# A change to a kernel

A Trainium2 kernel in raw Bass. Each change is traced through the code before it is run; then its result is given, and at the end why.

## The inputs

The reference program's inputs, by name, type and shape:

~~~text
L0_attn_x: float32 [4, 1024, 128]
L0_attn_wq: float32 [128, 128]
L0_attn_bq: float32 [128]
L0_attn_wk: float32 [128, 128]
L0_attn_bk: float32 [128]
L0_attn_wv: float32 [128, 128]
L0_attn_bv: float32 [128]
L0_attn_wo: float32 [128, 128]
L0_attn_bo: float32 [128]
L0_ffn_W1: float32 [128, 512]
L0_ffn_b1: float32 [512]
L0_ffn_W2: float32 [512, 128]
L0_ffn_b2: float32 [128]
L1_attn_W_Q: float32 [128, 1024]
L1_attn_W_K: float32 [128, 1024]
L1_attn_W_V: float32 [128, 1024]
L1_attn_gn_weight: float32 [128]
L1_attn_gn_bias: float32 [128]
L1_ffn_cn_w1: float32 [128, 128]
L1_ffn_cn_b1: float32 [128]
L1_ffn_cn_w2: float32 [128, 64]
L1_ffn_cn_b2: float32 [64]
L1_ffn_cn_w3: float32 [64, 32]
L1_ffn_cn_b3: float32 [32]
L1_ffn_cn_w4: float32 [32, 1]
L1_ffn_cn_b4: float32 [1]
L1_ffn_gc_w1: float32 [128, 64]
L1_ffn_gc_b1: float32 [64]
L1_ffn_gc_w2: float32 [64, 32]
L1_ffn_gc_b2: float32 [32]
L1_ffn_gc_w3: float32 [32, 1]
L1_ffn_gc_b3: float32 [1]
L1_ffn_adaptive_range: float32 [1]
~~~

## The kernel

This version passes the check below. Parts that the changes do not touch are left out, as marked.

~~~python
from contextlib import ExitStack
import numpy as np
import concourse.bass as bass
from concourse import mybir
F32 = mybir.dt.float32
BF16 = mybir.dt.bfloat16
ALU = mybir.AluOpType
ACT = mybir.ActivationFunctionType
AX = mybir.AxisListType
BATCH, SEQ, DIM = 4, 1024, 128
TOKENS = BATCH * SEQ
P = 128
N = 512
CPT = N // P
TILES = TOKENS // N
CHUNKS = TOKENS // P
CPB = SEQ // P
EPS = 1e-5
START = 1
HEADS, HD = 16, 8
GH = 4
GROUPS = HEADS // GH
PARTS = 3
# ... lines 24 to 33 left out
GN = 16
GW = DIM // GN
BASE_COUPLING = 0.1
CYCLES = 3
class Count:
    def __init__(self, base=0):
        self.base, self.n = base, 0
    def next(self):
        self.n += 1
        return self.base + self.n
def wait_apart(engine, sem, value, passed):
    engine.wait_ge(sem, value)
    engine.sem_inc(passed, 1)
# ... lines 47 to 54 left out
        at = PARTS * i * HD
# ... lines 56 to 60 left out
        def sb(name, shape, dt=F32):
            return ctx.enter_context(nc.sbuf_tensor(name, shape, dt))
        def sem(name):
            return ctx.enter_context(nc.semaphore(name))
        ps = ctx.enter_context(nc.psum_tensor("a_ps", [P, 5, N], F32))
        w = sb("a_w", [P, 5, P])
        bias = sb("a_bias", [P, 4])
# ... lines 68 to 89 left out
        passed = sem("a_passed")
        block = ctx.enter_context(nc.Block())
# ... lines 92 to 121 left out
        def _(pool):
            for primed in (*angled, v_read, *(s for pair in parts_stored for s in pair), *vals_stored):
                pool.sem_inc(primed, START)
            nc.gpsimd.memset(vals[:], 1.0).then_inc(ones_set, 1)
            nc.gpsimd.memset(held["k"][:].bitcast(F32), TWO_ONES).then_inc(rows_set, 1)
            with pool.Fori(0, TILES // 2) as i:
                for k in range(2):
                    for z in range(2):
                        pool.wait_ge(angled[z], START + i * 2 + k + 1)
                        nc.gpsimd.tensor_tensor(turned[:, z], cos_part[:, z], sin_part[:, z],
                                                ALU.add).then_inc(turned_ready[z], 1)
                    for z in range(2):
                        pool.wait_ge(mid_ready[z], i * 2 + k + 1)
                        nc.gpsimd.tensor_tensor(parts[:, z, k, 2], rest[:, z], parts[:, z, k, 1],
                                                ALU.subtract).then_inc(low_ready[z], 1)
# ... lines 137 to 156 left out
        def _(pe):
            pe.wait_ge(consts_loaded, 6 * 16)
            with pe.Fori(0, TILES // 2) as i:
                for k in range(2):
                    pe.wait_ge(x_loaded[k], i * 16 + 16)
                    for z in range(2):
                        pe.wait_ge(angled[z], START + i * 2 + k)
                        nc.tensor.matmul(ps[:, 2 * z], w[:, 2 * z], xt[:, k], start=True, stop=True)
                        nc.tensor.matmul(ps[:, 2 * z + 1], w[:, 2 * z + 1], xt[:, k],
                                         start=True, stop=True).then_inc(projected[z], 1)
                    pe.wait_ge(v_read, START + i * 2 + k)
                    for c in range(CPT):
                        last = nc.tensor.matmul(ps[:, 4, c * P:(c + 1) * P], xt[:, k, c * P:(c + 1) * P], w[:, 4],
                                                start=True, stop=True)
                    last.then_inc(v_projected, 1)
# ... lines 172 to 194 left out
def attend(nc, io, scr, held):
    LEAD = 5
    QBLOCKS = SEQ // P
    HALVES = SEQ // N
    PER_HEAD = QBLOCKS * HALVES
# ... lines 200 to 205 left out
    SPLIT_STEPS = 4
    STORES = GH * 2 * 16
    with ExitStack() as ctx:
        def sb(name, shape, dt=F32):
            return ctx.enter_context(nc.sbuf_tensor(name, shape, dt))
        def sem(name):
            return ctx.enter_context(nc.semaphore(name))
        max_ps = ctx.enter_context(nc.psum_tensor("b_max_ps", [P, BANKS, N], F32))
        score_ps = ctx.enter_context(nc.psum_tensor("b_score_ps", [P, BANKS, N], F32))
        out_ps = ctx.enter_context(nc.psum_tensor("b_out_ps", [P, HALVES, N], F32))
        q, k_, v, identf = held["q"], held["k"], held["v"], held["ident"]
        ident = sb("b_ident", [P, P], BF16)
        sums = sb("b_sums", [P, (BATCH - 1) * SEQ * HEADS // P])
# ... lines 219 to 230 left out
        chain = sem("b_chain")
# ... lines 232 to 235 left out
        out_read = sem("b_out_read")
        outs_stored = [sem(f"b_outs_stored{g}") for g in range(2)]
        passed = sem("b_passed")
        block = ctx.enter_context(nc.Block())
# ... lines 240 to 256 left out
        def _(sp):
# ... lines 258 to 261 left out
            def batch(b, last):
# ... lines 263 to 266 left out
                for j in range(GROUPS):
# ... lines 268 to 273 left out
                    at = tokens(b)
# ... lines 275 to 288 left out
        def _(pool):
            for primed in (probs_used, *outs_stored, probs_ready, *operands_loaded):
                pool.sem_inc(primed, START)
            def move_shift(count, j):
                wait_apart(pool, max_read, count, passed)
                for h in range(GH):
                    pool.dma_start(q[MAX_ROWS:SHIFT_ROWS, j, h], shift_t[PARTS * h:PARTS * (h + 1), j % 2]).then_inc(shift_loaded[j], 16)
            for n, (kind, a, _) in enumerate(items(0, LEAD)):
                if kind == "turn":
                    move_shift(n + 1, a)
            def batch(b, last):
                for n, (kind, a, _) in enumerate(items(LEAD, last)):
                    if kind == "turn":
                        move_shift(b * ITEMS + LEAD_ITEMS + n + 1, a)
            with pool.Fori(0, BATCH - 1) as b:
                batch(b, HEADS + LEAD)
            batch(BATCH - 1, HEADS)
            for j in range(GROUPS):
                pool.wait_ge(shift_loaded[j], BATCH * GH * 16)
        @block.scalar
        def _(act):
            def read_out(b, j):
                for half in range(HALVES):
                    step = PER_HEAD - HALVES + half
# ... lines 313 to 315 left out
            with act.Fori(0, BATCH) as b:
                for j in range(GROUPS):
                    for step in range(PER_HEAD):
                        for h in range(GH):
# ... lines 320 to 322 left out
                            nc.scalar.activation(probs[:, n % PROBS], score_ps[:, n % BANKS], ACT.Exp,
                                                 scale=float(1.0 / np.sqrt(np.float32(HD)))).then_inc(probs_ready, 1)
# ... lines 325 to 328 left out
        def _(dve):
# ... lines 330 to 332 left out
            def split(group, read, splits):
                chained = Count(splits * SPLIT_STEPS)
# ... lines 335 to 361 left out
            def batch(b, last):
                read_items(items(LEAD, last), b * ITEMS + LEAD_ITEMS, b * GROUPS + 1)
# ... lines 364 to 369 left out
        def _(pe):
# ... lines 371 to 393 left out
            def apply(b, j, step):
                kb, half = step // HALVES, step % HALVES
                if kb == 0:
                    pe.wait_ge(out_read, b * (GROUPS * HALVES) + j * HALVES + half + 1)
                for h in range(GH):
                    n = (j * PER_HEAD + step) * GH + h
                    pe.wait_ge(probs_ready, START + b * TILES_B + n + 1)
                    nc.tensor.matmul(out_ps[32 * h:32 * h + VW, half], v[:, j, kb, h * VW:(h + 1) * VW],
                                     probs[:, n % PROBS], start=(kb == 0), stop=(kb == QBLOCKS - 1)).then_inc(probs_used, 1)
            def batch(b, last):
# ... lines 404 to 434 left out
        last = dve.bn_stats(stats[:, c], y[:, c])
# ... lines 436 to 438 left out
        last = dve.bn_aggr(mean_var[:, c], stats[:, c])
# ... lines 440 to 444 left out
        last = dve.tensor_scalar(out(c), y[:, c:c + 1], mean_var[:, c, 0:1], inverse[:, c:c + 1],
                                 ALU.subtract, ALU.mult)
    last.then_inc(done, 1)
def project_out_and_ffn(nc, io, scr, held):
    FB = INTER // P
    with ExitStack() as ctx:
        def sb(name, shape, dt=F32):
            return ctx.enter_context(nc.sbuf_tensor(name, shape, dt))
        def sem(name):
            return ctx.enter_context(nc.semaphore(name))
# ... lines 455 to 459 left out
        x2b, x2t, gb = held["x2b"], held["x2T"], held["gn_b"]
        sums, eps = sb("c_sums", [P, HEADS * SEQ // P]), sb("c_eps", [P, 1])
# ... lines 462 to 466 left out
        stats = [sb(f"c_stats{s}", [P, CPT, 6]) for s in range(2)]
        mean_var = [sb(f"c_mean_var{s}", [P, CPT, 2]) for s in range(2)]
        deviation = [sb(f"c_deviation{s}", [P, CPT]) for s in range(2)]
        inverse = [sb(f"c_inverse{s}", [P, CPT]) for s in range(2)]
        eps_set = sem("c_eps_set")
# ... lines 472 to 476 left out
        chain = [sem(f"c_chain{s}") for s in range(2)]
        stats_ready = [sem(f"c_stats_ready{s}") for s in range(2)]
        deviation_ready = [sem(f"c_deviation_ready{s}") for s in range(2)]
# ... lines 480 to 484 left out
        passed = sem("c_passed")
        block = ctx.enter_context(nc.Block())
# ... lines 487 to 489 left out
        def _(sp):
            late = slice((BATCH - 1) * SEQ, TOKENS)
            sp.dma_start(sums[:], scr["z"][:, late].rearrange("h (a t) -> h a t", a=P // HEADS)).then_inc(sums_loaded, 16)
            def load(t, k):
                if not (isinstance(t, int) and t < 2):
                    wait_apart(sp, xb_ready, t - 1, passed)
                sp.dma_start(o[:, k], scr["o"][:, tile(t)]).then_inc(tile_loaded[k], 16)
                sp.dma_start(rz[:, k], scr["rz"][:, tile(t)].unsqueeze(1).broadcast_to([HEADS, HD, N])).then_inc(tile_loaded[k], 16)
                sp.dma_start(x[:, k], io["x"][tile(t)].rearrange("(c p) d -> p c d", p=P)).then_inc(tile_loaded[k], 16)
            for t in range(2):
                load(t, t)
            sp.wait_ge(sums_inverted, 1)
            sp.dma_start(scr["rz"][:, late].rearrange("h (a t) -> h a t", a=P // HEADS), sums[:]).then_inc(inverses_stored, 16)
            sp.wait_ge(inverses_stored, 16)
            with sp.Fori(1, TILES // 2) as i:
                for k in range(2):
                    load(i * 2 + k, k)
        @block.gpsimd
        def _(pool):
# ... lines 509 to 511 left out
            def scale(t, k, i):
# ... lines 513 to 516 left out
                nc.gpsimd.tensor_tensor(xb[:, k], x[:, k], bo[:], ALU.add).then_inc(xb_ready, 1)
            def residual(t, k):
                pool.wait_ge(normed[0], START + t + 1)
                if not (isinstance(t, int) and t < 2):
                    pool.wait_ge(y_read[1], START + t - 1)
                nc.gpsimd.tensor_tensor(x1b[:, k], x1[:, k], b2[:], ALU.add).then_inc(x1b_ready, 1)
            def keep_x2(t, k):
                pool.wait_ge(normed[1], START + t + 1)
                at = slice(t * CPT, (t + 1) * CPT) if isinstance(t, int) else bass.ds(t * CPT, CPT)
                nc.gpsimd.tensor_tensor(x2b[:, at], x2[:, k], gb[:].unsqueeze(1).broadcast_to([P, CPT, DIM]), ALU.add).then_inc(x2_kept, 1)
# ... lines 527 to 545 left out
        def _(act):
            act.wait_ge(eps_set, 1)
            def root(s, t):
                act.wait_ge(stats_ready[s], t + 1)
                nc.scalar.activation(deviation[s][:], mean_var[s][:, :, 1], ACT.Sqrt, bias=eps[:, 0:1]).then_inc(deviation_ready[s], 1)
            def read_turn1(t, k):
                act.wait_ge(turned[0], t + 1)
                nc.scalar.activation(x1t[:, k], turn1_ps[:], ACT.Copy).then_inc(x1t_ready, 1)
            def read_turn2(t):
                act.wait_ge(turned[1], t + 1)
                nc.scalar.activation(x2t[:, tile(t)], turn2_ps[:], ACT.Copy).then_inc(x2t_ready, 1)
            def relu(t, f):
                act.wait_ge(h_done, t * FB + f + 1)
                act.wait_ge(y_done, t)
                nc.scalar.activation(h[:, f], h_ps[:, f], ACT.Relu, bias=b1[:, f:f + 1]).then_inc(h_ready, 1)
            def step(t, k, first=False, last=False):
                relu(t, 0)
                if not first:
                    root(1, t - 1)
                relu(t, 1)
                if not last:
                    root(0, t + 1)
                for f in range(2, FB):
                    relu(t, f)
                if not last:
                    read_turn1(t + 1, 1 - k)
                if not first:
                    read_turn2(t - 1)
# ... lines 574 to 583 left out
        def _(pe):
# ... lines 585 to 597 left out
            def step(t, k, first=False, last=False):
# ... lines 599 to 624 left out
        def _(dve):
            dve.wait_ge(sums_loaded, 16)
            nc.vector.reciprocal(sums[:], sums[:]).then_inc(sums_inverted, 1)
            def start(s, t, k, nth):
# ... lines 629 to 631 left out
                if not (isinstance(t, int) and t == 0):
                    dve.wait_ge(normed[s], START + t)
                nc.vector.tensor_tensor(y[:], (wo_ps, y_ps)[s][:].rearrange("p (c d) -> p c d", c=CPT),
                                        (xb, x1b)[s][:, k], ALU.add).then_inc(y_read[s], 1)
                dve.wait_ge(y_read[s], START + t + 1)
                norm_stats(nc.vector, y, stats[s], mean_var[s], chain[0], Count(nth), stats_ready[s], passed)
            def finish(s, t, k, nth):
                dve.wait_ge(deviation_ready[s], t + 1)
                if s and not (isinstance(t, int) and t < 2):
                    dve.wait_ge(x2_kept, START + t - 1)
                norm_apply(nc.vector, (y1, y2)[s], lambda c: (x1, x2)[s][:, k, c:c + 1], deviation[s][:], inverse[s][:], mean_var[s],
                           chain[1], Count(nth), normed[s])
            def step(t, k, first=False, last=False):
                if not first:
                    start(1, t - 1, 1 - k, 2 * t)
                if not last:
                    start(0, t + 1, 1 - k, 1 if first else 2 * t + 1)
                    finish(0, t + 1, 1 - k, 1 if first else 2 * t)
                if not first:
                    finish(1, t - 1, 1 - k, 2 * t if last else 2 * t + 1)
            start(0, 0, 0, 0)
            finish(0, 0, 0, 0)
            step(0, 0, first=True)
            with dve.Fori(0, TILES // 2 - 1) as i:
                step(i * 2 + 1, 1)
                step(i * 2 + 2, 0)
# ... lines 658 to 664 stand in the diff
    ITEMS = ("a", "q", "k", "fq", "v", "fk", "g")
    BANKS = len(ITEMS)
    UPDATES = HALVES * (CPB - 1)
    with ExitStack() as ctx:
        def sb(name, shape, dt=F32):
            return ctx.enter_context(nc.sbuf_tensor(name, shape, dt))
        def sem(name):
            return ctx.enter_context(nc.semaphore(name))
        ps = ctx.enter_context(nc.psum_tensor("d_ps", [P, BANKS, HB, DIM], F32))
        out_ps = ctx.enter_context(nc.psum_tensor("d_out_ps", [P, N], F32))
        w, cos, sin, ident, mask, decay, keep = (held[n] for n in ("wqkv", "cos1", "sin1", "ident", "mask", "decay", "keep"))
        x2t = held["x2T"]
        xt = sb("d_xt", [P, 2, P])
        by_cos, by_sin = sb("d_by_cos", [P, 2, RHEADS, ROPE_DIM]), sb("d_by_sin", [P, 2, RHEADS, ROPE_DIM])
        rotated = sb("d_rotated", [P, 2, RHEADS, ROPE_DIM])
        qkv = sb("d_qkv", [P, 3, 2, RHEADS, DIM])
        qd = sb("d_qd", [P, RHEADS, DIM])
# ... lines 682 to 687 stand in the diff
        rotated_ready = [sem(f"d_rotated_ready{z}") for z in range(2)]
        passed_by = [sem(f"d_passed_by{z}") for z in range(2)]
        silu_done = [sem(f"d_silu_done{z}") for z in range(2)]
        v_ready = sem("d_v_ready")
        qd_ready = sem("d_qd_ready")
# ... lines 693 to 698 stand in the diff
        def tokens(b, c):
            at = b * SEQ + (CPB - 1 - c) * P
# ... lines 701 to 710 stand in the diff
                pool.sem_inc(primed, START)
            even, odd = slice(0, ROPE_DIM // 2), slice(ROPE_DIM // 2, ROPE_DIM)
            def rotate(n):
                for z in range(2):
                    pool.wait_ge(roped[z], n * HALVES + HALVES)
                    nc.gpsimd.tensor_tensor(rotated[:, z, :, even], by_cos[:, z, :, even], by_sin[:, z, :, odd], ALU.add)
                    nc.gpsimd.tensor_tensor(rotated[:, z, :, odd], by_cos[:, z, :, odd], by_sin[:, z, :, even],
# ... lines 718 to 733 stand in the diff
                for half in range(HALVES):
                    act.wait_ge(roped[z], n * HALVES + half + 1)
                    nc.scalar.activation(qkv[:, z, k, heads(half), ROPE_DIM:], bank("qk"[z], half)[:, :, ROPE_DIM:],
                                         ACT.Silu).then_inc(passed_by[z], 1)
                act.wait_ge(rotated_ready[z], n + 1)
                nc.scalar.activation(qkv[:, z, k, :, 0:ROPE_DIM], rotated[:, z], ACT.Silu).then_inc(silu_done[z], 1)
            def read_flip(n, z):
                for half in range(HALVES):
                    act.wait_ge(made[("fq", "fk")[z]], n * HALVES + half + 1)
                    nc.scalar.activation(qkt[:, z, heads(half)], bank(("fq", "fk")[z], half), ACT.Copy).then_inc(flip_read[z], 1)
            def read_v(n, k):
# ... lines 745 to 751 stand in the diff
                    if ahead:
# ... lines 753 to 771 stand in the diff
            def rope(n, c, z):
                for half in range(HALVES):
                    dve.wait_ge(made["qk"[z]], n * HALVES + half + 1)
                    src = bank("qk"[z], half)[:, :, 0:ROPE_DIM]
                    angles = [t[:, c:c + 1].broadcast_to([P, HB, ROPE_DIM]) for t in (cos, sin)]
                    nc.vector.tensor_tensor(by_cos[:, z, heads(half)], src, angles[0], ALU.mult)
                    nc.vector.tensor_tensor(by_sin[:, z, heads(half)], src, angles[1], ALU.mult).then_inc(roped[z], 1)
            def decay_q(n, k):
                dve.wait_ge(silu_done[0], n + 1)
                nc.vector.tensor_scalar(qd[:], qkv[:, 0, k], decay[:, 0:1], None, ALU.mult).then_inc(qd_ready, 1)
# ... lines 782 to 791 stand in the diff
                                                ALU.mult).then_inc(a_masked, 1)
                    if ahead:
                        for z in range(2):
                            rope(n + 1, (c + 1) % CPB, z)
                    for half in range(HALVES if c < CPB - 1 else 0):
                        dve.wait_ge(made["g"], b * UPDATES + (c * HALVES + half + 1))
                        dve.wait_ge(state_ready, b * UPDATES + (1 + c * HALVES))
                        flat = state[:, heads(half)].rearrange("p h v -> p (h v)")
                        nc.vector.scalar_tensor_tensor(out=flat, in0=flat, scalar=keep[:, c:c + 1],
                                                       in1=bank("g", half).rearrange("p h v -> p (h v)"),
# ... lines 802 to 808 stand in the diff
                for half in range(HALVES):
                    if kind == "q" and not (isinstance(n, int) and n == 0):
                        pe.wait_ge(v_ready, n * HALVES)
                    nc.tensor.matmul(bank(kind, half).rearrange("p h v -> p (h v)"), xt[:, k],
                                     w[:, "qkv".index(kind), half * N:(half + 1) * N], start=True, stop=True).then_inc(made[kind], 1)
# ... lines 814 to 835 left out
            def batch(b, last):
                for c in range(CPB):
                    n, k = b * CPB + c, c % 2
                    ahead = not (last and c == CPB - 1)
# ... lines 840 to 843 left out
                    pe.wait_ge(out_read, START + n)
                    if c:
                        pe.wait_ge(state_ready, b * UPDATES + (1 + c * HALVES))
                        for h in range(RHEADS):
                            nc.tensor.matmul(out_ps[:, 0:P], qkt[:, 1, h], state[:, h], start=(h == 0), stop=False)
# ... lines 849 to 851 left out
                    for h in range(RHEADS):
                        prod = nc.tensor.matmul(out_ps[:, 0:P], am[:, h], qkv[:, 2, k, h],
# ... lines 854 to 859 left out
                    if c < CPB - 1:
                        pe.wait_ge(qd_ready, b * (CPB - 1) + (c + 1))
                        for half in range(HALVES):
                            if half and ahead:
                                pe.wait_ge(flip_read[0], n * HALVES + (HALVES + 1))
# ... lines 865 to 952 stand in the diff
        def sb(name, shape, dt=F32):
            return ctx.enter_context(nc.sbuf_tensor(name, shape, dt))
        def sem(name):
            return ctx.enter_context(nc.semaphore(name))
        def psum(name, shape):
            return ctx.enter_context(nc.psum_tensor(name, shape, F32))
        turn_ps, l1_ps, l2_ps = psum("f_turn_ps", [P, 2, N]), psum("f_l1_ps", [P, 2, N]), psum("f_l2_ps", [P, 2, N])
        l3_ps, l4_ps = psum("f_l3_ps", [P, N]), psum("f_l4_ps", [P, N])
        ident, mean, sign, cb, w1, w2, w3, w4 = (held[n] for n in ("ident", "mean", "sign", "cb", "cw1", "cw2", "cw3", "cw4"))
        gw1, gw2, gw3, gb1, gb2 = (held[n] for n in ("gw1", "gw2", "gw3", "gb1", "gb2"))
        half_b = sb("f_half_b", [P, 2])
        ranges = sb("f_ranges", [P, 2])
        ctx_sb, g1s, g2s, tanh_g = sb("f_ctx", [P, BATCH]), sb("f_g1s", [64, BATCH]), sb("f_g2s", [32, BATCH]), sb("f_tanh_g", [P, BATCH])
        by_batch, base = sb("f_by_batch", [P, BATCH]), sb("f_base", [P, SETS, CPT, 4])
# ... lines 967 to 971 left out
        chain, base_ready = sem("f_chain"), sem("f_base_ready")
# ... lines 973 to 976 left out
        passed = sem("f_passed")
        block = ctx.enter_context(nc.Block())
        def groups(t):
            return t.rearrange("p c (g w) -> p c g w", g=4)
        @block.gpsimd
        def _(pool):
            for primed in (updated, turn_read, g1_ready, g2_ready, g3_ready, tanh_ready, l1_done):
                pool.sem_inc(primed, START)
            with pool.Fori(0, CYCLES) as cycle:
                for s in range(SETS):
                    pool.wait_ge(signed_ready, cycle * SETS + s + 1)
                    old = groups(xc[:, s * 16:(s + 1) * 16])
                    nc.gpsimd.tensor_tensor(twisted[:, :, 2:4], old[:, :, 0:2],
                                            signed[:].rearrange("p q c g -> p (q c) g")[:, :, 2:4].unsqueeze(3).broadcast_to([P, 16, 2, 32]),
                                            ALU.mult).then_inc(twist_ready, 1)
        @block.scalar
        def _(act):
            act.wait_ge(small_ready, 1)
            act.wait_ge(global_done, 1)
            nc.scalar.activation(g1s[:], l1_ps[0:64, 0, 0:BATCH], ACT.Gelu, bias=gb1[:, 0:1]).then_inc(global_read, 1)
            act.wait_ge(global_done, 2)
            nc.scalar.activation(g2s[:], l2_ps[0:32, 0, 0:BATCH], ACT.Gelu, bias=gb2[:, 0:1]).then_inc(global_read, 1)
            act.wait_ge(global_done, 3)
            nc.scalar.activation(tanh_g[:], l3_ps[:, 0:BATCH], ACT.Tanh, scale=0.5, bias=half_b[:, 1:2]).then_inc(global_read, 1)
            with act.Fori(0, CYCLES) as cycle:
                for s in range(SETS):
                    def gelu1(q):
                        n = s * 4 + q
                        act.wait_ge(l1_done, START + cycle * TILES + n + 1)
                        nc.scalar.activation(g1[:, q % 2], l1_ps[:, q % 2], ACT.Gelu, bias=cb[:, 0:1]).then_inc(g1_ready, 1)
                    def gelu2(pair):
                        act.wait_ge(l2_done, cycle * TILES + s * 4 + pair * 2 + 2)
                        nc.scalar.activation(g2[:, pair], l2_ps[:, pair], ACT.Gelu, bias=cb[:, 1:2]).then_inc(g2_ready, 1)
                    def read_turn(q):
# ... lines 1011 to 1013 left out
                        nc.scalar.activation(xt[:, q % 2], turn_ps[:, q % 2], ACT.Copy).then_inc(turn_read, 1)
# ... lines 1015 to 1025 left out
                    nc.scalar.activation(g3[:], l3_ps[:], ACT.Gelu, bias=cb[:, 2:3]).then_inc(g3_ready, 1)
                    act.wait_ge(l4_done, cycle * SETS + s + 1)
                    nc.scalar.activation(tanh_t[:, s].rearrange("p c q -> p (c q)"), l4_ps[:, 0:16], ACT.Tanh, scale=0.5,
                                         bias=half_b[:, 0:1]).then_inc(tanh_ready, 1)
        @block.tensor
        def _(pe):
# ... lines 1032 to 1036 left out
            nc.tensor.matmul(l1_ps[0:64, 0, 0:BATCH], gw1[:], ctx_sb[:], start=True, stop=True).then_inc(global_done, 1)
            pe.wait_ge(global_read, 1)
            nc.tensor.matmul(l2_ps[0:32, 0, 0:BATCH], gw2[:], g1s[:], start=True, stop=True).then_inc(global_done, 1)
            pe.wait_ge(global_read, 2)
            nc.tensor.matmul(l3_ps[:, 0:BATCH], gw3[:], g2s[:], start=True, stop=True).then_inc(global_done, 1)
# ... lines 1042 to 1087 left out
        def _(dve):
            nc.vector.tensor_scalar(half_b[:], cb[:, 3:5], 0.5, None, ALU.mult)
            nc.vector.tensor_scalar(ranges[:, 0:1], cb[:, 5:6], 0.3, None, ALU.mult)
            nc.vector.tensor_scalar(ranges[:, 1:2], cb[:, 5:6], 0.7, None, ALU.mult).then_inc(small_ready, 1)
            dve.wait_ge(mean_done, 1)
            nc.vector.tensor_copy(ctx_sb[:], turn_ps[:, 0, 0:BATCH]).then_inc(ctx_ready, 1)
            dve.wait_ge(global_read, 3)
            dve.wait_ge(small_ready, 1)
            nc.vector.tensor_scalar(by_batch[:], tanh_g[:], ranges[:, 1:2], BASE_COUPLING, ALU.mult, ALU.add).then_inc(base_ready, 1)
# ... lines 1097 to 1102 left out
            CHAIN = 2
            with dve.Fori(0, CYCLES) as cycle:
                for s in range(SETS):
                    chained = Count(cycle * (SETS * CHAIN) + s * CHAIN)
                    dve.wait_ge(tanh_ready, START + cycle * SETS + s + 1)
                    nc.vector.scalar_tensor_tensor(out=coupling[:], in0=tanh_t[:, s], scalar=ranges[:, 0:1], in1=base[:, s],
                                                   op0=ALU.mult, op1=ALU.add).then_inc(chain, 1)
                    dve.wait_ge(chain, chained.next())
                    nc.vector.tensor_tensor(signed[:], coupling[:].rearrange("p c q -> p q c").unsqueeze(3).broadcast_to([P, 4, CPT, 4]),
                                            sign[:].unsqueeze(1).unsqueeze(1).broadcast_to([P, 4, CPT, 4]), ALU.mult).then_inc(signed_ready, 1)
                    dve.wait_ge(signed_ready, cycle * SETS + s + 1)
                    old = groups(xc[:, s * 16:(s + 1) * 16])
                    nc.vector.tensor_tensor(twisted[:, :, 0:2], old[:, :, 2:4],
                                            signed[:].rearrange("p q c g -> p (q c) g")[:, :, 0:2].unsqueeze(3).broadcast_to([P, 16, 2, 32]),
                                            ALU.mult).then_inc(chain, 1)
                    dve.wait_ge(chain, chained.next())
                    dve.wait_ge(twist_ready, cycle * SETS + s + 1)
                    nc.vector.tensor_tensor(xc[:, s * 16:(s + 1) * 16], xc[:, s * 16:(s + 1) * 16],
                                            twisted[:].rearrange("p c g w -> p c (g w)"), ALU.add).then_inc(updated, 1)
def last_norm(nc, x3, xc, out):
    with ExitStack() as ctx:
        def sb(name, shape, dt=F32):
            return ctx.enter_context(nc.sbuf_tensor(name, shape, dt))
        def sem(name):
            return ctx.enter_context(nc.semaphore(name))
        y, normed = sb("g_y", [P, 2, CPT, DIM]), sb("g_normed", [P, 2, CPT, DIM])
        stats, mean_var, eps = sb("g_stats", [P, CPT, 6]), sb("g_mean_var", [P, CPT, 2]), sb("g_eps", [P, 1])
        deviation, inverse = sb("g_deviation", [P, CPT]), sb("g_inverse", [P, CPT])
        eps_set, y_ready, chain, stats_ready = sem("g_eps_set"), sem("g_y_ready"), sem("g_chain"), sem("g_stats_ready")
        deviation_ready, done = sem("g_deviation_ready"), sem("g_done")
        stored = [sem(f"g_stored{k}") for k in range(2)]
        passed = sem("g_passed")
        block = ctx.enter_context(nc.Block())
        @block.sync
        def _(sp):
            with sp.Fori(0, TILES // 2) as i:
                for k in range(2):
                    wait_apart(sp, done, START + i * 2 + k + 1, passed)
                    sp.dma_start(out[bass.ds((i * 2 + k) * N, N)].rearrange("(c p) d -> p c d", p=P), normed[:, k]).then_inc(stored[k], 16)
            for k in range(2):
                sp.wait_ge(stored[k], START + TILES // 2 * 16)
        @block.gpsimd
        def _(pool):
            for primed in (done, *stored):
                pool.sem_inc(primed, START)
            nc.gpsimd.memset(eps[:], EPS).then_inc(eps_set, 1)
            with pool.Fori(0, TILES // 2) as i:
                for k in range(2):
                    at = bass.ds((i * 2 + k) * CPT, CPT)
                    pool.wait_ge(done, START + i * 2)
                    nc.gpsimd.tensor_tensor(y[:, k], x3[:, at], xc[:, at], ALU.add).then_inc(y_ready, 1)
        @block.scalar
        def _(act):
            act.wait_ge(eps_set, 1)
            with act.Fori(0, TILES) as t:
                act.wait_ge(stats_ready, t + 1)
                nc.scalar.activation(deviation[:], mean_var[:, :, 1], ACT.Sqrt, bias=eps[:, 0:1]).then_inc(deviation_ready, 1)
        @block.vector
        def _(dve):
            with dve.Fori(0, TILES // 2) as i:
                for k in range(2):
                    t = i * 2 + k
                    chained = Count(t * 2)
                    dve.wait_ge(y_ready, t + 1)
                    norm_stats(nc.vector, y[:, k], stats, mean_var, chain, chained, stats_ready, passed)
                    dve.wait_ge(deviation_ready, t + 1)
                    dve.wait_ge(stored[k], START + i * 16)
                    norm_apply(nc.vector, y[:, k], lambda c: normed[:, k, c:c + 1], deviation[:], inverse[:], mean_var, chain, chained, done)
def scratch(nc):
    def dram(name, shape, dt=F32):
        return nc.dram_tensor(f"scratch_{name}", shape, dt, kind="Internal").ap()
    return {
        "parts": [dram(f"parts{z}", (PARTS * HD * HEADS, TOKENS), BF16) for z in range(2)],
        "vals": dram("vals", (TOKENS, HEADS * VW)),
        "o": dram("o", (DIM, TOKENS)),
# ... lines 1178 to 1180 left out
def build(nc, io, out):
    scr = scratch(nc)
    with ExitStack() as ctx:
        def sb(name, shape, dt=F32):
            return ctx.enter_context(nc.sbuf_tensor(name, shape, dt))
        names = ("ident", "woT", "w1", "b1", "w2", "bo", "b2", "wqkv", "cos1", "sin1", "mask", "decay", "keep", "gn_w", "gn_b",
                 "cw1", "cw2", "cw3", "cw4", "cb", "gw1", "gw2", "gw3", "gb1", "gb2", "mean", "sign")
        held = {name: sb(f"held_{name}", io[name].shape) for name in names}
        with ExitStack() as operands:
            def operand(name, shape, dt=F32):
                return operands.enter_context(nc.sbuf_tensor(name, shape, dt))
            held["q"] = operand("held_q", [P, GROUPS, GH, SEQ], BF16)
            held["k"] = operand("held_k", [P, GROUPS, GH, SEQ], BF16)
            held["v"] = operand("held_v", [P, GROUPS, CPB, GH * VW])
            project_and_split(nc, io, scr, held)
            attend(nc, io, scr, held)
# ... lines 1197 to 1204 stand in the diff
    import numpy as _np
    f = _np.float32
    a = {k: _np.asarray(v) for k, v in x.items()}
    col = lambda v: _np.ascontiguousarray(v.reshape(-1, 1))
    arrays = {"x": a["L0_attn_x"].reshape(TOKENS, DIM)}
    arrays["xT"] = _np.ascontiguousarray(arrays["x"].T)
    other = _np.arange(DIM).reshape(HEADS, 2, HD // 2)[:, ::-1].reshape(-1)
    wq, wk, wv = a["L0_attn_wq"], a["L0_attn_wk"], a["L0_attn_wv"]
    by_dim = _np.arange(DIM).reshape(HEADS, HD).T.reshape(-1)
# ... lines 1214 to 1228 left out
    arrays["w2"] = _np.ascontiguousarray(a["L0_ffn_W2"].reshape(INTER // P, P, DIM).transpose(1, 0, 2))
# ... lines 1230 to 1244 left out
    arrays["gn_w"] = _np.tile(a["L1_attn_gn_weight"], (P, 1))
# ... lines 1246 to 1268 left out
def kernel(**inputs):
# ... lines 1270 to 1274 left out
    io = {k[3:]: nc.dram_tensor(k, v.shape, _mybir.dt.from_np(v.dtype), kind="ExternalInput").ap()
# ... lines 1276 to 1280 left out
~~~

## The check

Each version is built for the chip and then run in the instruction-level simulator with its race detector on. The run must end, and the outputs must be finite and agree with the reference within bounds. A version can fail by a data race, a semaphore race, a deadlock, NaN or inf, wrong values, a read of memory that it has not written, or a refusal by the build. The simulator fills memory that was never written with NaN and refuses most reads of bytes that still belong to an earlier tile. The race detector takes semaphore waits and drains, with what follows from them, as order. Queue order serves between TensorE's matmuls and transposes, except in the row-tile case below; on another engine it does not order a compute instruction's write after an earlier compute instruction's read, whatever the distance. It also counts as data races, when nothing orders them, two engines on one PSUM bank and 32-partition quadrant, reads included; two matmuls from different row tiles of one tiling mode into one bank and quadrant; and two Pool instructions in which different Q7 cores both read or both write the same 16 partitions, the cores being counted from each operand's start partition. A wait on an engine's compute instruction covers its earlier compute instructions. Most reads of SBUF or PSUM bytes last written under another tensor's name are refused, padding included.

## Change 1, to the kernel above

~~~diff
--- before.py
+++ after.py
@@ -658,7 +658,7 @@
             step(TILES - 1, 1, last=True)
             start(1, TILES - 1, 1, 2 * TILES - 1)
             finish(1, TILES - 1, 1, 2 * TILES - 1)
-def retain(nc, held, r):
+def retain(nc, held, r, x3, xc):
     RW = RHEADS * DIM
     HB = N // DIM
     HALVES = RHEADS // HB
@@ -682,6 +682,15 @@
         qkt = sb("d_qkt", [P, 2, RHEADS, P])
         am = sb("d_am", [P, RHEADS, P])
         state = sb("d_state", [P, RHEADS, DIM])
+        x2b, gw, eps = held["x2b"], held["gn_w"], sb("e_eps", [P, 1])
+        G = CPB * GN
+        means, sums = sb("e_means", [P, G]), sb("e_sums", [P, G])
+        centred = sb("e_centred", [P, CPB, DIM])
+        squares = sb("e_squares", [P, CPB, DIM])
+        y = sb("e_y", [P, CPB, DIM])
+        squared, deviation, inverse = (sb(f"e_{n}", [P, G]) for n in ("squared", "deviation", "inverse"))
+        stats, mean_var = sb("e_stats", [P, CPB, 6]), sb("e_mean_var", [P, CPB, 2])
+        spread, shrink = sb("e_spread", [P, CPB]), sb("e_shrink", [P, CPB])
         made = {kind: sem(f"d_made_{kind}") for kind in ITEMS}
         xt_ready = sem("d_xt_ready")
         roped = [sem(f"d_roped{z}") for z in range(2)]
@@ -693,6 +702,13 @@
         flip_read = [sem(f"d_flip_read{z}") for z in range(2)]
         a_masked, state_ready = sem("d_a_masked"), sem("d_state_ready")
         out_done, out_read = sem("d_out_done"), sem("d_out_read")
+        eps_set = sem("e_eps_set")
+        means_ready, centred_ready, squares_ready = sem("e_means_ready"), sem("e_centred_ready"), sem("e_squares_ready")
+        squared_ready, deviation_ready = sem("e_squared_ready"), sem("e_deviation_ready")
+        scaled_ready, weighted_ready = sem("e_scaled_ready"), sem("e_weighted_ready")
+        stats_ready, spread_ready, chain = sem("e_stats_ready"), sem("e_spread_ready"), sem("e_chain")
+        x3_ready, copied = sem("e_x3_ready"), sem("e_copied")
+        passed = sem("e_passed")
         block = ctx.enter_context(nc.Block())
         def bank(kind, half):
             return ps[:, (ITEMS.index(kind) * HALVES + half) % BANKS]
@@ -701,10 +717,17 @@
             return slice(at, at + P) if isinstance(b, int) else bass.ds(at, P)
         def heads(half):
             return slice(half * HB, (half + 1) * HB)
-        def batches(engine, batch):
-            with engine.Fori(0, BATCH - 1) as b:
+        def span(b, at, count):
+            return slice(at, at + count) if isinstance(b, int) else bass.ds(at, count)
+        def groups(t):
+            return t.rearrange("p c (g w) -> p (c g) w", w=GW)
+        def batches(engine, batch, norm):
+            batch(0, False)
+            with engine.Fori(1, BATCH - 1) as b:
                 batch(b, False)
             batch(BATCH - 1, True)
+            for step in norm(BATCH - 1):
+                step()
         @block.gpsimd
         def _(pool):
             for primed in (out_read,):
@@ -718,16 +741,32 @@
                                             ALU.add).then_inc(rotated_ready[z], 1)
             def fetch(b, c):
                 nc.gpsimd.tensor_copy(xt[:, c % 2], x2t[:, tokens(b, c)]).then_inc(xt_ready, 1)
+            nc.gpsimd.memset(eps[:], EPS).then_inc(eps_set, 1)
             fetch(0, 0)
             fetch(0, 1)
+            def norm(b):
+                at = span(b, b * CPB, CPB)
+                def centre():
+                    pool.wait_ge(means_ready, b + 1)
+                    nc.gpsimd.tensor_tensor(groups(centred[:]), groups(r[:, at]), means[:].unsqueeze(2).broadcast_to([P, G, GW]),
+                                            ALU.subtract).then_inc(centred_ready, 1)
+                def weigh():
+                    pool.wait_ge(scaled_ready, b + 1)
+                    nc.gpsimd.tensor_tensor(y[:], squares[:], gw[:].unsqueeze(1).broadcast_to([P, CPB, DIM]),
+                                            ALU.mult).then_inc(weighted_ready, 1)
+                return centre, weigh
             def batch(b, last):
+                centre, weigh = norm(b - 1)
+                steps = {0: centre, 4: weigh} if not (isinstance(b, int) and b == 0) else {}
                 for c in range(CPB):
                     n = b * CPB + c
                     rotate(n)
+                    if c in steps:
+                        steps[c]()
                     if not (last and c >= CPB - 2):
                         pool.wait_ge(made["v"], n * HALVES + HALVES)
                         fetch(b + (c + 2) // CPB, (c + 2) % CPB)
-            batches(pool, batch)
+            batches(pool, batch, norm)
         @block.scalar
         def _(act):
             def activate(n, k, z):
@@ -745,7 +784,24 @@
                 for half in range(HALVES):
                     act.wait_ge(made["v"], n * HALVES + half + 1)
                     nc.scalar.activation(qkv[:, 2, k, heads(half)], bank("v", half), ACT.Silu).then_inc(v_ready, 1)
+            def norm(b):
+                at = span(b, b * CPB, CPB)
+                def square():
+                    act.wait_ge(centred_ready, b + 1)
+                    nc.scalar.activation(squares[:], centred[:], ACT.Square).then_inc(squares_ready, 1)
+                def group_root():
+                    act.wait_ge(squared_ready, b + 1)
+                    nc.scalar.activation(deviation[:], squared[:], ACT.Sqrt, scale=1.0 / GW, bias=eps[:, 0:1]).then_inc(deviation_ready, 1)
+                def root():
+                    act.wait_ge(stats_ready, b + 1)
+                    nc.scalar.activation(spread[:], mean_var[:, :, 1], ACT.Sqrt, bias=eps[:, 0:1]).then_inc(spread_ready, 1)
+                def copy():
+                    act.wait_ge(x3_ready, b + 1)
+                    nc.scalar.activation(xc[:, at], x3[:, at], ACT.Copy).then_inc(copied, 1)
+                return square, group_root, root, copy
             def batch(b, last):
+                square, group_root, root, copy = norm(b - 1)
+                steps = {1: square, 2: group_root, 6: root, 7: copy} if not (isinstance(b, int) and b == 0) else {}
                 for c in range(CPB):
                     n, k = b * CPB + c, c % 2
                     ahead = not (last and c == CPB - 1)
@@ -753,19 +809,21 @@
                         activate(n + 1, 1 - k, 0)
                         activate(n + 1, 1 - k, 1)
                     act.wait_ge(out_done, n + 1)
-                    at = b * CPB + (CPB - 1 - c)
-                    nc.scalar.activation(r[:, slice(at, at + 1) if last else bass.ds(at, 1)], out_ps[:, 0:P].unsqueeze(1), ACT.Copy,
+                    nc.scalar.activation(r[:, span(b, b * CPB + (CPB - 1 - c), 1)], out_ps[:, 0:P].unsqueeze(1), ACT.Copy,
                                          scale=decay[:, 1:2]).then_inc(out_read, 1)
                     if ahead:
                         read_flip(n + 1, 0)
                         read_v(n + 1, 1 - k)
                         read_flip(n + 1, 1)
+                    if c in steps:
+                        steps[c]()
+            act.wait_ge(eps_set, 1)
             activate(0, 0, 0)
             activate(0, 0, 1)
             read_flip(0, 0)
             read_v(0, 0)
             read_flip(0, 1)
-            batches(act, batch)
+            batches(act, batch, norm)
         @block.vector
         def _(dve):
             nc.vector.memset(state[:], 0.0).then_inc(state_ready, 1)
@@ -782,10 +840,51 @@
             for z in range(2):
                 rope(0, 0, z)
             decay_q(0, 0)
+            def norm(b):
+                at = span(b, b * CPB, CPB)
+                CHAIN = 5
+                chained = Count(b * CHAIN)
+                def mean():
+                    dve.wait_ge(out_read, START + b * CPB + CPB)
+                    nc.vector.tensor_reduce(sums[:], groups(r[:, at]), AX.X, ALU.add).then_inc(chain, 1)
+                    dve.wait_ge(chain, chained.next())
+                    nc.vector.tensor_scalar(means[:], sums[:], 1.0 / GW, None, ALU.mult).then_inc(means_ready, 1)
+                def variance():
+                    dve.wait_ge(squares_ready, b + 1)
+                    nc.vector.tensor_reduce(squared[:], groups(squares[:]), AX.X, ALU.add).then_inc(squared_ready, 1)
+                def invert():
+                    dve.wait_ge(deviation_ready, b + 1)
+                    nc.vector.reciprocal(inverse[:], deviation[:]).then_inc(chain, 1)
+                    dve.wait_ge(chain, chained.next())
+                    nc.vector.tensor_tensor(groups(squares[:]), groups(centred[:]), inverse[:].unsqueeze(2).broadcast_to([P, G, GW]),
+                                            ALU.mult).then_inc(scaled_ready, 1)
+                def residual():
+                    dve.wait_ge(weighted_ready, b + 1)
+                    nc.vector.tensor_tensor(y[:], y[:], x2b[:, at], ALU.add).then_inc(chain, 1)
+                    dve.wait_ge(chain, chained.next())
+                    for c in range(CPB):
+                        last = nc.vector.bn_stats(stats[:, c], y[:, c])
+                    last.then_inc(chain, 1)
+                    wait_apart(dve, chain, chained.next(), passed)
+                    for c in range(CPB):
+                        last = nc.vector.bn_aggr(mean_var[:, c], stats[:, c])
+                    last.then_inc(stats_ready, 1)
+                def apply():
+                    dve.wait_ge(spread_ready, b + 1)
+                    nc.vector.reciprocal(shrink[:], spread[:]).then_inc(chain, 1)
+                    dve.wait_ge(chain, chained.next())
+                    for c in range(CPB):
+                        last = nc.vector.tensor_scalar(x3[:, span(b, b * CPB + c, 1)], y[:, c:c + 1], mean_var[:, c, 0:1],
+                                                       shrink[:, c:c + 1], ALU.subtract, ALU.mult)
+                    last.then_inc(x3_ready, 1)
+                return mean, variance, invert, residual, apply
             def batch(b, last):
+                steps = dict(zip((0, 2, 3, 5, 6), norm(b - 1))) if not (isinstance(b, int) and b == 0) else {}
                 for c in range(CPB):
                     n, k = b * CPB + c, c % 2
                     ahead = not (last and c == CPB - 1)
+                    if c in steps:
+                        steps[c]()
                     for half in range(HALVES):
                         dve.wait_ge(made["a"], n * HALVES + half + 1)
                         nc.vector.tensor_tensor(am[:, heads(half)], bank("a", half), mask[:].unsqueeze(1).broadcast_to([P, HB, P]),
@@ -802,7 +901,7 @@
                                                        op0=ALU.mult, op1=ALU.add).then_inc(state_ready, 1)
                     if ahead and c != CPB - 2:
                         decay_q(n + 1, 1 - k)
-            batches(dve, batch)
+            batches(dve, batch, norm)
         @block.tensor
         def _(pe):
             def project(n, k, kind):
@@ -865,88 +964,7 @@
                             for h in range(half * HB, (half + 1) * HB):
                                 prod = nc.tensor.matmul(bank("g", half)[:, h % HB], qd[:, h], qkv[:, 2, k, h], start=True, stop=True)
                             prod.then_inc(made["g"], 1)
-            batches(pe, batch)
-def group_norm(nc, held, r, x3, xc):
-    with ExitStack() as ctx:
-        def sb(name, shape, dt=F32):
-            return ctx.enter_context(nc.sbuf_tensor(name, shape, dt))
-        def sem(name):
-            return ctx.enter_context(nc.semaphore(name))
-        x2b, gw, eps = held["x2b"], held["gn_w"], sb("e_eps", [P, 1])
-        G = CPB * GN
-        means, sums = sb("e_means", [P, G]), sb("e_sums", [P, G])
-        centred, squares, scaled = (sb(f"e_{n}", [P, CPB, DIM]) for n in ("centred", "squares", "scaled"))
-        weighted, y = sb("e_weighted", [P, CPB, DIM]), sb("e_y", [P, CPB, DIM])
-        squared, deviation, inverse = (sb(f"e_{n}", [P, G]) for n in ("squared", "deviation", "inverse"))
-        stats, mean_var = sb("e_stats", [P, CPB, 6]), sb("e_mean_var", [P, CPB, 2])
-        spread, shrink = sb("e_spread", [P, CPB]), sb("e_shrink", [P, CPB])
-        eps_set = sem("e_eps_set")
-        means_ready, centred_ready, squares_ready = sem("e_means_ready"), sem("e_centred_ready"), sem("e_squares_ready")
-        squared_ready, deviation_ready = sem("e_squared_ready"), sem("e_deviation_ready")
-        scaled_ready, weighted_ready = sem("e_scaled_ready"), sem("e_weighted_ready")
-        stats_ready, spread_ready, chain = sem("e_stats_ready"), sem("e_spread_ready"), sem("e_chain")
-        x3_ready, copied = sem("e_x3_ready"), sem("e_copied")
-        passed = sem("e_passed")
-        block = ctx.enter_context(nc.Block())
-        def groups(t):
-            return t.rearrange("p c (g w) -> p (c g) w", w=GW)
-        @block.gpsimd
-        def _(pool):
-            for primed in (x3_ready,):
-                pool.sem_inc(primed, START)
-            nc.gpsimd.memset(eps[:], EPS).then_inc(eps_set, 1)
-            with pool.Fori(0, BATCH) as b:
-                at = bass.ds(b * CPB, CPB)
-                pool.wait_ge(means_ready, b + 1)
-                nc.gpsimd.tensor_tensor(groups(centred[:]), groups(r[:, at]), means[:].unsqueeze(2).broadcast_to([P, G, GW]),
-                                        ALU.subtract).then_inc(centred_ready, 1)
-                pool.wait_ge(scaled_ready, b + 1)
-                nc.gpsimd.tensor_tensor(weighted[:], scaled[:], gw[:].unsqueeze(1).broadcast_to([P, CPB, DIM]), ALU.mult).then_inc(weighted_ready, 1)
-        @block.scalar
-        def _(act):
-            act.wait_ge(eps_set, 1)
-            with act.Fori(0, BATCH) as b:
-                act.wait_ge(centred_ready, b + 1)
-                nc.scalar.activation(squares[:], centred[:], ACT.Square).then_inc(squares_ready, 1)
-                act.wait_ge(squared_ready, b + 1)
-                nc.scalar.activation(deviation[:], squared[:], ACT.Sqrt, scale=1.0 / GW, bias=eps[:, 0:1]).then_inc(deviation_ready, 1)
-                act.wait_ge(stats_ready, b + 1)
-                nc.scalar.activation(spread[:], mean_var[:, :, 1], ACT.Sqrt, bias=eps[:, 0:1]).then_inc(spread_ready, 1)
-                act.wait_ge(x3_ready, START + b + 1)
-                nc.scalar.activation(xc[:, bass.ds(b * CPB, CPB)], x3[:, bass.ds(b * CPB, CPB)], ACT.Copy).then_inc(copied, 1)
-        @block.vector
-        def _(dve):
-            CHAIN = 5
-            with dve.Fori(0, BATCH) as b:
-                at = bass.ds(b * CPB, CPB)
-                chained = Count(b * CHAIN)
-                nc.vector.tensor_reduce(sums[:], groups(r[:, at]), AX.X, ALU.add).then_inc(chain, 1)
-                dve.wait_ge(chain, chained.next())
-                nc.vector.tensor_scalar(means[:], sums[:], 1.0 / GW, None, ALU.mult).then_inc(means_ready, 1)
-                dve.wait_ge(squares_ready, b + 1)
-                nc.vector.tensor_reduce(squared[:], groups(squares[:]), AX.X, ALU.add).then_inc(squared_ready, 1)
-                dve.wait_ge(deviation_ready, b + 1)
-                nc.vector.reciprocal(inverse[:], deviation[:]).then_inc(chain, 1)
-                dve.wait_ge(chain, chained.next())
-                nc.vector.tensor_tensor(groups(scaled[:]), groups(centred[:]), inverse[:].unsqueeze(2).broadcast_to([P, G, GW]),
-                                        ALU.mult).then_inc(scaled_ready, 1)
-                dve.wait_ge(weighted_ready, b + 1)
-                nc.vector.tensor_tensor(y[:], weighted[:], x2b[:, at], ALU.add).then_inc(chain, 1)
-                dve.wait_ge(chain, chained.next())
-                for c in range(CPB):
-                    last = nc.vector.bn_stats(stats[:, c], y[:, c])
-                last.then_inc(chain, 1)
-                wait_apart(dve, chain, chained.next(), passed)
-                for c in range(CPB):
-                    last = nc.vector.bn_aggr(mean_var[:, c], stats[:, c])
-                last.then_inc(stats_ready, 1)
-                dve.wait_ge(spread_ready, b + 1)
-                nc.vector.reciprocal(shrink[:], spread[:]).then_inc(chain, 1)
-                dve.wait_ge(chain, chained.next())
-                for c in range(CPB):
-                    last = nc.vector.tensor_scalar(x3[:, bass.ds(b * CPB + c, 1)], y[:, c:c + 1], mean_var[:, c, 0:1],
-                                                   shrink[:, c:c + 1], ALU.subtract, ALU.mult)
-                last.then_inc(x3_ready, 1)
+            batches(pe, batch, lambda b: ())
 def couple(nc, held, x3, xc):
     SETS = TILES // 4
     with ExitStack() as ctx:
@@ -1197,8 +1215,7 @@
         held["x2b"], held["x2T"] = sb("held_x2b", [P, CHUNKS, DIM]), sb("held_x2T", [P, TOKENS])
         project_out_and_ffn(nc, io, scr, held)
         r, x3, xc = (sb(name, [P, CHUNKS, DIM]) for name in ("r", "x3", "xc"))
-        retain(nc, held, r)
-        group_norm(nc, held, r, x3, xc)
+        retain(nc, held, r, x3, xc)
         couple(nc, held, x3, xc)
         last_norm(nc, x3, xc, out)
 def _layout(x):
~~~

### Trace

1. The diff, hunk by hunk.
 - `retain` gains `x3, xc`.
 - The normalisation buffers (`e_eps`, `means`, `sums`, `centred`, `squares`, `y`, `squared`, `deviation`, `inverse`, `stats`, `mean_var`, `spread`, `shrink`) move into it. `scaled` and `weighted` disappear, replaced by `squares` and `y`.
 - The `e_` semaphores move in; `x3_ready` is no longer primed.
 - `batches` peels batch 0, loops over 1 and 2, runs batch 3 as an int, then runs `norm(3)` straight through.
 - Pool gets the `eps` memset, `centre` at c=0 and `weigh` at c=4.
 - ACT gets `square`, `group_root`, `root`, `copy` at c=1, 2, 6, 7, each at the end of the trip. The `r` write uses `span`.
 - DVE gets `mean`, `variance`, `invert`, `residual`, `apply` at c=0, 2, 3, 5, 6, each at the start of the trip.
 - PE passes an empty norm. `group_norm` and its call go.

2. Peeled loop. Trips are b=0 (int), 1 and 2 (register), 3 (int). In batch 0, Pool and ACT call `norm(-1)`, which only builds `slice(-8, 0)` and closures; `steps` is `{}`. DVE skips the call. The `project` test `isinstance(n, int) and n == 0` now sees n=1..8 in batch 0 and still waits on `v_ready`. This closes.

3. Counts. `chain` gets 1 (mean) + 1 (invert) + 2 (residual) + 1 (apply) = 5 per batch, and `Count(b * CHAIN)` with b replaced by b-1 starts at 0, 5, 10, 15. `next()` is taken in call order. `x3_ready` without priming meets `act.wait_ge(x3_ready, b + 1)`. The counts agree.

4. Reused buffers. Does `invert` overwrite `squares` while `variance` reads it? `invert` waits `deviation_ready`, which ACT raises after `squared_ready`, which `variance` raises: ordered. Does the next `square` overwrite `squares` under `weigh`? ACT's `root` waits `stats_ready`, raised after DVE waited `weighted_ready`: ordered. Does the next `weigh` overwrite `y` under `apply`? It waits `scaled_ready` of the next batch, a later DVE instruction than `apply`, and such a wait covers earlier ones: ordered.

5. Other buffers across batches. `means` and `sums` are rewritten after DVE waited `squares_ready`, which follows `centre` and the earlier `means_ready`. `centred` is rewritten after Pool waited `scaled_ready`. `mean_var` and `stats` are rewritten after `squares_ready` of the new batch, which follows that batch's `means_ready` and so the old `apply`. `spread` is rewritten after ACT waited `x3_ready`. No unordered pair appears.

6. Operands. `centre` and `weigh` on Pool read and write SBUF only, all from partition 0, so the same Q7 core serves the same partitions. `r` is written by ACT before `mean` reads it, through `out_read >= START + (b-1)*8 + 8`; Pool follows through `means_ready`. `eps` is set before ACT's first wait ends. `x2b` was filled in the earlier block. The dropped buffers reduce the set being moved; several shapes are in left-out lines, so no total is formed.

7. The engines now interleave, so each normalisation wait must be tested against the waits around it. Take b=1, n = 8 + c. At c=0 DVE runs `mean`, needing out_read of chunk 7. ACT raises that at its batch 0, c=7, after `activate(8)`, which needs `rope(8)` (DVE, batch 0, c=7, already past) and `rotate(8)` (Pool, batch 1, c=0, ahead of `centre`). No cycle shows there.

8. c=1 and c=2. DVE's `variance` at the start of c=2 waits `squares_ready`, raised by ACT at the end of c=1. ACT's c=1 needs `activate(10)`, served by DVE's `rope(10)` in c=1, and out_done of chunk 9, whose mask DVE did in c=1. So ACT can get there without DVE's c=2. Likewise `invert` at the start of c=3 waits `deviation_ready` from ACT's end of c=2, which needs `squared_ready` from the start of DVE's c=2 and `rope(11)` from c=2. Both are one trip apart and close on the printed lines; the rest of PE's order is left out.

9. c=4 and c=5. Pool's `weigh` follows `rotate(12)`, fed by DVE's c=3, and waits `scaled_ready` from the start of DVE's c=3. DVE's `residual` at the start of c=5 waits `weighted_ready` from Pool's c=4. Pool needs nothing of DVE's c=5 before that. It closes.

10. c=6: is `root` also one trip ahead of `apply`? DVE's map is `dict(zip((0, 2, 3, 5, 6), norm(b - 1)))` with return order `mean, variance, invert, residual, apply`, so `apply` runs at c=6, before that trip's mask and ropes. Its first line is `dve.wait_ge(spread_ready, b + 1)`, here the value 1. ACT's map is `{1: square, 2: group_root, 6: root, 7: copy}`: `root` sits at the end of ACT's c=6, not c=5.

11. What ACT needs first in its c=6, n=14: `activate(15, ...)`, with `act.wait_ge(roped[z], n * HALVES + half + 1)` for n=15. The increment comes from `rope(n + 1, (c + 1) % CPB, z)` in DVE's c=6, issued after `steps[c]()`. The ropes before it covered only up to chunk 14 (DVE's c=5). ACT also needs `out_done` 15, whose matmuls read `am` of chunk 14, masked in DVE's c=6 after `apply`.

12. Can another increment release it? `spread_ready` is raised only by `root`, and the priming loop is `for primed in (out_read,)`. `roped` is raised only by `rope`. DVE runs its waits in program order, so `rope(15)` cannot pass the blocked `apply`; ACT cannot pass `activate(15)` to reach `root`. The cycle is DVE `apply` → ACT `root` → ACT `activate(15)` → DVE `rope(15)` → DVE `apply`. It holds on every schedule.

13. Remaining places. `copy` at the end of ACT's c=7 would wait `x3_ready` from DVE's c=6, which is harmless by itself. The final straight `norm(3)` on all engines has no interleaving, and there the same waits run in a consistent order.

14. Weighing. Buffer reuse, counts and operands hold. The one fault is the placement of `root` against `apply` at c=6 of batch 1, met with certainty on the first pipelined batch; no race was found ahead of it. The forecast is a deadlock with DVE on `spread_ready` and ACT on `roped`.

Verdict before the run: it deadlocks (chance of passing: 3 in 100).

### Result

The version deadlocked.

~~~text
DeadlockException: Deadlock detected!
simulate(): machine quiescent with 43 timeline(s) still parked — deadlock:
  core 0 I-10569: parked on SemWait { wait: SyncWait { sync_type: semaphore, id: 215, ant_name: Some("e_spread_ready"), wait_mode: sem_ge_reg, wait_value: None, wait_reg: Some("DVE_DVE_batches_fori_10280_i_snap_10283") }, receive_overhead_ns: 7 }
  core 0 I-12058: parked on SemWait { wait: SyncWait { sync_type: semaphore, id: 202, ant_name: Some("d_a_masked"), wait_mode: sem_ge_reg, wait_value: None, wait_reg: Some("PE_tmp_11983") }, receive_overhead_ns: 29 }
  core 0 I-12690: parked on SemWait { wait: SyncWait { sync_type: semaphore, id: 97, ant_name: Some("barrier_Pool_Activation_PE_DVE_SP_release"), wait_mode: sem_ge_imm, wait_value: Some(1), wait_reg: None }, receive_overhead_ns: 0 }
[cut]
~~~

## Trying a fix

Steps 10 to 12 found it: I-10569 is DVE's `apply` on `e_spread_ready`, which `root` at the end of ACT's c=6 cannot raise. I-12058, PE on `d_a_masked`, fits the masks held behind `apply`. The message is cut. `root` has to end ACT's c=5.

~~~diff
--- before.py
+++ after.py
@@ -802,5 +802,5 @@
             def batch(b, last):
                 square, group_root, root, copy = norm(b - 1)
-                steps = {1: square, 2: group_root, 6: root, 7: copy} if not (isinstance(b, int) and b == 0) else {}
+                steps = {1: square, 2: group_root, 5: root, 7: copy} if not (isinstance(b, int) and b == 0) else {}
                 for c in range(CPB):
                     n, k = b * CPB + c, c % 2
~~~

`stats_ready` comes from the start of DVE's c=5, and ACT's c=5 needs only masks and ropes that DVE issues in that trip, so `root` precedes `apply` at c=6. `copy` at c=7 still follows. Counts, buffer order and space stay as they were. What remains is PE's left-out order and a race later than the deadlock; the spacing matches `square` and `variance`, which the run passed. Chance of passing: 88 in 100.

The patched version passed the check.

The run confirms that `root` at ACT's c=5 cures the cycle; the patched version was not run on a chip. It keeps the whole change and gives up no planned overlap that the printed lines show. Moving `apply` to DVE's c=7 instead also looks sufficient, untested. The forecast's "needs only masks and ropes" is false: ACT also waits there for PE's results and Pool's `rotated_ready`.

## Why change 1 failed

The rule comes from the code: each engine meets its waits in program order, so a producer must not need, ahead of its increment, anything that the waiting engine issues behind the wait. Before the change the norm stood alone in `group_norm`'s block, with no ropes or masks between its waits. A chip would hang too: the Trainium skill's page "Debugging Trainium Hangs" lists unsatisfiable semaphore waits as a cause.

The trace in hindsight. The forecast was right, and steps 10 to 12 decided it. Recounted, n = 8 + 6 = 14, the last rope issued before `apply` served chunk 14, and the chain count is 1 + 1 + 2 + 1 = 5. Steps 7, 8 and 9 rest partly on left-out lines of PE's order. The deadlock says nothing of the race checks across batches in steps 4 and 5; the pass of the patched version supports them, since it keeps those buffers and moves only `root`.

To carry over. When a chain of steps handed between engines is interleaved into another pipelined loop, compare for each wait the trip and the place within the trip of producer and consumer, and list what the producing engine must first receive, directly or through another engine, that the waiting engine issues only behind the wait.
